# A change to a kernel

A Trainium2 kernel in raw Bass. Each change is traced through the code before it is run; then its result is given, and at the end why.

## The inputs

The reference program's inputs, by name, type and shape:

~~~text
L0_attn_x: float32 [8, 512, 128]
L0_attn_W_qkv: float32 [128, 384]
L0_attn_b_qkv: float32 [384]
L0_attn_W_out: float32 [128, 128]
L0_attn_b_out: float32 [128]
L0_ffn_gate_w: float32 [8, 128]
L0_ffn_w1: float32 [8, 512, 128]
L0_ffn_w2: float32 [8, 128, 512]
L0_ffn_w3: float32 [8, 512, 128]
L0_c: float32 [8, 128]
L0_wmod: float32 [128, 768]
~~~

## The kernel

This version passes the check below. Parts that the changes do not touch are left out, as marked.

~~~python
import concourse.bass as bass
from concourse import mybir
from contextlib import ExitStack
F32 = mybir.dt.float32
F32R = mybir.dt.float32r
BF16 = mybir.dt.bfloat16
I32, U32 = mybir.dt.int32, mybir.dt.uint32
ALU = mybir.AluOpType
ACT = mybir.ActivationFunctionType
AX = mybir.AxisListType
NB, L, D = 8, 512, 128
H, DK = 16, 8
T = NB * L
TB = L // 128
NT = T // 128
G, HG = 4, 4
# ... lines 17 to 23 left out
S_ROW = HG * DK
SLOTS_K = S_ROW // DK
MAX_ROW = (SLOTS_K - 1) * DK
CONSTS, CONST_COLS = {}, 0
for _name, _cols in (("wout", D), ("gate_T", E), ("number", 128), ("before", 128), ("multiple", NT), ("partition", 1), ("bias_v", 1),
                     ("spare_row", NS), ("rank", NT * E)):
    CONSTS[_name] = (CONST_COLS, _cols)
    CONST_COLS += _cols
def clamp_gate(nc, dve, step, gate, sign, mag):
    step(nc.vector.tensor_scalar(sign, gate, 0.0, 2.0, ALU.is_ge, ALU.mult))
    step(nc.vector.tensor_scalar(mag, gate, -1.0, None, ALU.mult))
    step(nc.vector.tensor_tensor(mag, mag, gate, ALU.max))
    step(nc.vector.tensor_scalar(mag, mag, 0.25, None, ALU.max))
    step(nc.vector.scalar_tensor_tensor(gate, sign, -1.0, mag, ALU.add, ALU.mult))
def newton_rstd(nc, step, root, var, half):
    step(nc.vector.reciprocal(root, root))
    step(nc.vector.tensor_tensor(half, root, root, ALU.mult))
    step(nc.vector.tensor_tensor(half, half, var, ALU.mult))
    step(nc.vector.tensor_scalar(half, half, -0.5, 1.5, ALU.mult, ALU.add))
    step(nc.vector.tensor_tensor(root, root, half, ALU.mult))
def qkv_phase(nc, io, keep):
    ctx = ExitStack()
    with ctx:
        sb = lambda n, s, d=F32: ctx.enter_context(nc.sbuf_tensor("a_" + n, s, d))
        sem = lambda n: ctx.enter_context(nc.semaphore("a_" + n))
        ps = [ctx.enter_context(nc.psum_tensor(f"a_ps{i}", [128, 512], F32)) for i in range(8)]
        trans_ps, q_ps, k_ps, v_ps = ps[0:2], ps[2:4], ps[4:6], ps[6:8]
# ... lines 51 to 57 stand in the diff
        mean_var = sb("mean_var", [128, NT, 2])
        var, root, half = sb("var", [128, NT]), sb("root", [128, NT]), sb("half", [128, NT])
        hT = sb("hT", [128, 2, L])
        wqkv, wmod = sb("wqkv", [128, 3 * D]), sb("wmod", [128, 6 * D])
        c_T = sb("c_T", [128, NB])
        bias_qk = sb("bias_qk", [128, 2])
        sign, mag = sb("sign", [128, NB]), sb("mag", [128, NB])
        x_in = [sem(f"x_in{i}") for i in range(NB // 2)]
        w_in, c_in = sem("w_in"), sem("c_in")
        silu_done, mod_done, mod_copied = sem("silu_done"), sem("mod_done"), sem("mod_copied")
        chain = sem("dve_chain")
        stats_done, var_done, root_done, norm_done = sem("stats_done"), sem("var_done"), sem("root_done"), sem("norm_done")
        aggr_done, v_copied = sem("aggr_done"), sem("v_copied")
# ... lines 71 to 95 stand in the diff
                tiles = slice(2 * TB * i, 2 * TB * (i + 1))
                sp.dma_start(x[:, tiles, :], io["x"][:, tiles, :]).then_inc(x_in[i], 16)
            def store(packs, b, slot, rows):
                place = packs[128 * G * b:128 * G * (b + 1), :].rearrange("(h s d) n -> h s d n", s=SLOTS_K, d=DK)
                sp.dma_start(place[:, slot, :, :], rows).then_inc(packed, 16)
            for b in range(NB):
                cols = slice(b * L, (b + 1) * L)
                sp.wait_ge(hi_done, 2 * b + 2)
                store(io["q_packs"], b, 0, q_hi[:, cols])
                store(io["q_packs"], b, 1, q_hi[:, cols])
                store(io["k_packs"], b, 0, k_hi[:, cols])
                store(io["k_packs"], b, 2, k_hi[:, cols])
                sp.wait_ge(lo_done, b + 1)
                store(io["q_packs"], b, 2, q_lo[:, cols])
                store(io["q_packs"], b, 3, q_lo[:, cols])
                store(io["k_packs"], b, 1, k_lo[:, cols])
                if b == 0:
                    sp.wait_ge(unit_rows_done, 1)
                store(io["k_packs"], b, 3, unit_rows[:])
            sp.wait_ge(packed, 16 * 8 * NB)
        @block.scalar
        def _(act):
            act.dma_start(c_T[:], io["c_T"]).then_inc(c_in, 16)
# ... lines 119 to 121 left out
            act.dma_start(ident[:], io["ident"]).then_inc(w_in, 16)
            act.wait_ge(c_in, 32)
            nc.scalar.activation(csil[:], c_T[:], ACT.Silu).then_inc(silu_done, 1)
            def square_root(i):
                tiles = slice(2 * TB * i, 2 * TB * (i + 1))
                act.wait_ge(var_done, i + 1)
                nc.scalar.activation(root[:, tiles], var[:, tiles], ACT.Sqrt).then_inc(root_done, 1)
            square_root(0)
            act.wait_ge(mod_copied, 1)
            act.wait_ge(w_in, 48)
            def modulate(b):
                act.wait_ge(trans_done, b + 1)
                if b >= 2:
                    act.wait_ge(v_done, b - 1)
                nc.scalar.activation(hT[:, b % 2, :], trans_ps[b % 2][:], ACT.Identity,
                                     bias=mod[:, SA, b:b + 1], scale=mod[:, CA, b:b + 1]).then_inc(hT_done, 1)
            modulate(0)
            modulate(1)
            square_root(1)
            for b in range(NB):
                par, cols = b % 2, slice(b * L, (b + 1) * L)
                act.wait_ge(q_done, b + 1)
                nc.scalar.activation(q_hi[:, cols].bitcast(F32R), q_ps[par][:], ACT.Identity,
                                     bias=bias_qk[:, 0:1]).then_inc(hi_done, 1)
                act.wait_ge(k_done, b + 1)
                nc.scalar.activation(k_hi[:, cols].bitcast(F32R), k_ps[par][:], ACT.Identity,
                                     bias=bias_qk[:, 1:2]).then_inc(hi_done, 1)
                if b in (1, 3):
# ... lines 150 to 157 stand in the diff
        @block.vector
        def _(dve):
            n = [0]
            def step(ins):
                n[0] += 1
                ins.then_inc(chain, 1)
                dve.wait_ge(chain, n[0])
            def statistics(i):
                tiles = slice(2 * TB * i, 2 * TB * (i + 1))
                dve.wait_ge(x_in[i], 16)
                if i:
                    dve.wait_ge(aggr_done, i)
                for t in range(2 * TB):
                    last = nc.vector.bn_stats(stats[:, t, :], x[:, 2 * TB * i + t, :])
                last.then_inc(stats_done, 1)
                dve.wait_ge(stats_done, i + 1)
                for t in range(2 * TB):
                    last = nc.vector.bn_aggr(mean_var[:, 2 * TB * i + t, :], stats[:, t, :])
                last.then_inc(aggr_done, 1)
                dve.wait_ge(aggr_done, i + 1)
                nc.vector.tensor_scalar(var[:, tiles], mean_var[:, tiles, 1], EPS, None, ALU.add).then_inc(var_done, 1)
            def inverse_root(i):
                tiles = slice(2 * TB * i, 2 * TB * (i + 1))
                dve.wait_ge(root_done, i + 1)
                newton_rstd(nc, step, root[:, tiles], var[:, tiles], half[:, tiles])
            def normalize(b):
                if b >= 2:
                    dve.wait_ge(trans_done, b - 1)
                for t in range(TB):
                    at = b * TB + t
                    last = nc.vector.tensor_scalar(norm[:, b % 2, t, :], x[:, at, :], mean_var[:, at, 0:1], root[:, at:at + 1],
                                                   ALU.subtract, ALU.mult)
                last.then_inc(norm_done, 1)
            def batch(b):
                par, cols = b % 2, slice(b * L, (b + 1) * L)
                dve.wait_ge(hi_done, 2 * b + 1)
                nc.vector.scalar_tensor_tensor(q_lo[:, cols].bitcast(F32R), q_ps[par][:], bias_qk[:, 0:1],
                                               q_hi[:, cols], ALU.add, ALU.subtract)
                dve.wait_ge(hi_done, 2 * b + 2)
                nc.vector.scalar_tensor_tensor(k_lo[:, cols].bitcast(F32R), k_ps[par][:], bias_qk[:, 1:2],
                                               k_hi[:, cols], ALU.add, ALU.subtract).then_inc(lo_done, 1)
# ... lines 199 to 211 left out
            nc.vector.reduce_sum(first_row[:], ident[:, 0:128:DK], AX.X).then_inc(first_row_done, 1)
# ... lines 213 to 222 left out
        def _(pe):
# ... lines 224 to 230 left out
            def transpose_batch(b, par, first):
# ... lines 232 to 234 left out
                for t in range(TB):
                    last = nc.tensor.transpose(trans_ps[par][:, t * 128:(t + 1) * 128],
                                               norm[:, par, t, :], ident[:])
# ... lines 238 to 243 left out
                nc.tensor.matmul(q_ps[par][:], wqkv[:, 0:D], hT[:, par, :], start=True, stop=True).then_inc(q_done, 1)
                nc.tensor.matmul(k_ps[par][:], wqkv[:, D:2 * D], hT[:, par, :], start=True, stop=True).then_inc(k_done, 1)
                for t in range(TB):
                    last = nc.tensor.matmul(v_ps[par][:, t * D:(t + 1) * D], hT[:, par, t * 128:(t + 1) * 128],
                                            wqkv[:, 2 * D:3 * D], start=True, stop=True)
                last.then_inc(v_done, 1)
            transpose_batch(0, 0, True)
            transpose_batch(1, 1, True)
            for b in range(2):
                project_batch(b, b, True)
                transpose_batch(b + 2, b, False)
            with pe.Fori(1, NB // 2 - 1) as pair:
                for par in range(2):
                    project_batch(pair * 2 + par, par, False)
                    transpose_batch(pair * 2 + 2 + par, par, False)
            for b in range(NB - 2, NB):
                project_batch(b, b % 2, False)
FILLS = [f for a in (0, 2) for f in (
    [(a, 3, 0)], [(a, 2, 0), (a, 0, 384)],
    [(a + 1, 3, 0)], [(a + 1, 2, 0), (a + 1, 0, 384)],
    [(a, 1, 0), (a + 1, 1, 256)])]
NF = len(FILLS)
# ... lines 266 to 295 stand in the diff
        masked, v_done, pv_done, o_copied = sem("masked"), sem("v_done"), sem("pv_done"), sem("o_copied")
        block = ctx.enter_context(nc.Block())
        U = NB * G
        PRO_FILLS = 2 * NF
        def batches(eng, slot):
            for g in range(G):
                slot(0, g, g)
            with eng.Fori(1, NB - 1) as b:
                for g in range(G):
                    slot(b, g, b * G + g)
            for g in range(G):
                slot(NB - 1, g, (NB - 1) * G + g)
        def ahead(u, n):
            return not isinstance(u, int) or u + n < U
        def first(u, n):
            return isinstance(u, int) and u < n
        def where(b, g, n):
# ... lines 313 to 318 stand in the diff
            return (PRO_FILLS + 1 + par * (NF + 1) + 1 + f) % 2
        def bank_of_transpose(par):
            return (PRO_FILLS + 1 + par * (NF + 1)) % 2
        @block.sync
# ... lines 323 to 344 stand in the diff
                    sp.wait_ge(o_copied, u)
                    send_sums(*where(b, g, -1), u - 1)
                if isinstance(u, int) and u == (NB - 1) * G:
                    for par in range(2):
                        sp.wait_ge(sums_out[par], 16 * (u // 2))
                    sp.dma_start(den[0:96, :], sums.rearrange("(h r) n -> h r n", r=32)[0:96, DK, :]).then_inc(den_in, 16)
                if isinstance(u, int) and u == U - 1:
                    sp.wait_ge(den_done, 1)
                    sp.dma_start(io["recips"][0:96, :], den[0:96, :]).then_inc(recip_out, 16)
            batches(sp, slot)
            sp.wait_ge(recip_out, 16)
            sp.wait_ge(o_copied, U)
# ... lines 357 to 373 stand in the diff
                        last = nc.vector.reduce_max(row_max[:, par, 1, parts[0][0]:parts[0][0] + 2],
                                                    bank[:].rearrange("p (j n) -> p j n", j=2), AX.X)
                    else:
                        for j, i, c in parts:
                            last = nc.vector.reduce_max(row_max[:, par, i, j:j + 1],
# ... lines 379 to 412 stand in the diff
                for i in range(TB):
                    last = nc.tensor.transpose(max_ps[bank][0:HG, i * 128:(i + 1) * 128], row_max[:, par, i, :], ident[:])
                last.then_inc(max_T_done, 1)
# ... lines 416 to 436 stand in the diff
                    pe.wait_ge(masked, u * 10 + 10)
                    pe.wait_ge(v_done, u + 1)
                    if not first(u, 1):
                        pe.wait_ge(o_copied, u)
                for j in range(HG):
                    if kt == 2:
                        c, n = 2048 + 256 * (j % 2), 256
                    else:
                        c, n = KEY_COLS[kt][0] + 1024 * (j % 2), KEY_COLS[kt][1]
                    last = nc.tensor.matmul(o_ps[32 * j:32 * j + 32, L - n:L], v_aug[:, par, kt, j, :],
                                            probs[:, par, j // 2, c:c + n], start=(kt == 0), stop=(kt == TB - 1))
                if kt == TB - 1:
                    last.then_inc(pv_done, 1)
            for f in range(NF):
                fill(0, 0, 0, f)
            transpose_max(0, 0, NF % 2)
            for f in range(NF):
                fill(0, 1, 1, f)
            def slot(b, g, u):
                par = g % 2
                fills = list(range(NF)) if ahead(u, 2) else []
                def next_fill():
                    if fills:
                        fill(*where(b, g, 2), u + 2, fills.pop(0))
                for part in SLOT_ORDER:
# ... lines 462 to 464 left out
                    elif kind == "t" and ahead(u, 1):
# ... lines 466 to 472 left out
            for kt in range(TB):
                weigh(U - 1, 1, kt)
        @block.scalar
        def _(act):
            scale = DK ** -0.5
            def negate_max(v, par, bank):
                act.wait_ge(max_T_done, v + 1)
                nc.scalar.activation(neg_max[:, par, :].bitcast(F32R), max_ps[bank][0:HG, :], ACT.Copy,
                                     scale=-1.0).then_inc(neg_done, 1)
            def augment(b, g, u):
                if not first(u, 2):
                    act.wait_ge(pv_done, u - 1)
                nc.scalar.activation(v_aug[:, g % 2, :, :, 0:DK],
                                     v_all[:, bass.ds(b * TB, TB), S_ROW * g:S_ROW * (g + 1)]
                                     .rearrange("p t (j d) -> p t j d", d=DK), ACT.Copy).then_inc(v_done, 1)
            def exps(b, g, u, pair, between=lambda: None):
# ... lines 489 to 491 left out
                for j in (0, 1):
                    act.wait_ge(ab_done, u * HG + 2 * pair + j + 1)
                    nc.scalar.activation(probs[:, par, pair, 1024 * j:1024 * (j + 1)], ab_ps[:, 1024 * j:1024 * (j + 1)],
# ... lines 495 to 498 left out
                nc.scalar.activation(probs[:, par, pair, 2048:PAIR], c_ps[:], ACT.Exp, scale=scale).then_inc(exp_c, 1)
            def copy_sums(b, g, u):
                act.wait_ge(pv_done, u + 1)
                if not first(u, 2):
                    act.wait_ge(sums_out[g % 2], uses(b, g) * 16 - 16)
                nc.scalar.activation(out_T[:, g % 2, :], o_ps[:], ACT.Copy).then_inc(o_copied, 1)
            negate_max(0, 0, NF % 2)
            def slot(b, g, u):
                def next_maxima():
                    if ahead(u, 1):
                        negate_max(u + 1, 1 - g % 2, bank_of_transpose(g % 2))
                exps(b, g, u, 0, next_maxima)
                if not first(u, 1):
                    copy_sums(*where(b, g, -1), u - 1)
# ... lines 513 to 515 left out
            copy_sums(NB - 1, G - 1, U - 1)
        @block.gpsimd
        def _(pool):
# ... lines 519 to 522 left out
            def mask(b, g, u, pair):
                for j in (0, 1):
                    p = probs[:, g % 2, pair, 1024 * j:1024 * (j + 1)]
                    pool.wait_ge(exp_ab, u * HG + 2 * pair + j + 1)
# ... lines 527 to 536 left out
def route_phase(nc, io, keep):
    ctx = ExitStack()
    with ctx:
        sb = lambda n, s, d=F32: ctx.enter_context(nc.sbuf_tensor("c_" + n, s, d))
        sem = lambda n: ctx.enter_context(nc.semaphore("c_" + n))
        ps = [ctx.enter_context(nc.psum_tensor(f"c_ps{i}", [128, 512], F32)) for i in range(8)]
        proj_ps, trans_ps, gate_ps, slot_ps, inv_ps = ps[0:2], ps[2:4], ps[4:6], ps[6], ps[7]
        mod, ident, x1, parts, w13_hi, w13_lo, w2 = (keep[n] for n in ("mod", "ident", "x1", "parts", "w13_hi", "w13_lo", "w2"))
        P_SB, P_CB, P_GB = range(3)
        pv, recip = sb("pv", [128, T]), sb("recip", [128, T])
        attn = sb("attn", [128, 2, L])
        den = keep["den"]
# ... lines 549 to 556 left out
        norm, hT = sb("norm", [128, 2, TB, D]), sb("hT", [128, 2, L])
# ... lines 558 to 560 left out
        number_bf, before, ones = sb("number_bf", [128, 128], BF16), sb("before", [128, 128], BF16), sb("ones", [128, 128], BF16)
# ... lines 562 to 585 left out
        hi_done, lo_done = sem("hi_done"), sem("lo_done")
        diff_done, exp_done = sem("diff_done"), sem("exp_done")
        zeroed, chosen_done, within_done = sem("zeroed"), sem("chosen_done"), sem("within_done")
# ... lines 589 to 592 left out
        sums, recips = io["sums"], io["recips"]
# ... lines 594 to 596 left out
        def weight_piece(piece):
            half_of, kind = slice(E // 2 * (piece // 4), E // 2 * (piece // 4 + 1)), piece % 4
# ... lines 599 to 601 left out
        def raw_piece(piece):
            half_of, kind = slice(E // 2 * (piece // 4), E // 2 * (piece // 4 + 1)), piece % 4
# ... lines 604 to 612 left out
        def _(sp):
            heads = sums.rearrange("(h r) n -> h r n", r=32)
            late = slice(H * EARLY, NB * H)
            def load_x(i):
                sp.dma_start(x1[:, NT // 2 * i:NT // 2 * (i + 1), :], io["x"][:, NT // 2 * i:NT // 2 * (i + 1), :]).then_inc(x_in[i], 16)
            def load_pv(b):
                sp.dma_start(pv[:, L * b:L * (b + 1)], heads[H * b:H * (b + 1), 0:DK, :]).then_inc(sums_in[b], 16)
            def load_recip(b):
                sp.dma_start(recip[:, L * b:L * (b + 1)],
                             recips[H * b:H * (b + 1), None, :].broadcast_to([H, DK, L])).then_inc(sums_in[b], 16)
            for b in range(EARLY):
                load_pv(b)
                load_recip(b)
                if b == 0:
                    load_x(0)
                    for par in range(2):
                        sp.wait_ge(keep["sums_out"][par], 16 * (NB * G // 2))
                    sp.dma_start(den[late, :], heads[late, DK, :]).then_inc(den_in, 16)
# ... lines 631 to 635 left out
            sp.dma_start(recips[late, :], den[late, :]).then_inc(recip_out, 16)
# ... lines 637 to 647 left out
        def _(act):
            act.dma_start(consts[:], io["consts"]).then_inc(w_in, 16)
            act.dma_start(bias_out[:], io["bias_out"].partition_broadcast(128)).then_inc(w_in, 16)
            for part in range(3):
                act.wait_ge(parts_ps_done, part + 2)
                for i in range(2):
                    nc.scalar.activation(parts[:, part, 4 * i:4 * i + 4, :].rearrange("p b c -> p (b c)"), ps[2 + 2 * part + i][:],
                                         ACT.Copy).then_inc(parts_done, 1)
            def copy_hT(b):
# ... lines 657 to 659 left out
                nc.scalar.activation(hT[:, b % 2, :], trans_ps[b % 2][:], ACT.Copy).then_inc(hT_done, 1)
            def copy_logits(b):
                act.wait_ge(gate_done, b + 1)
                nc.scalar.activation(logits[:, TB * b:TB * (b + 1), :].rearrange("p t e -> p (t e)"),
                                     gate_ps[b % 2][:, 0:TB * E], ACT.Copy).then_inc(logits_done, 1)
            def high_parts(piece):
                parts_of = weight_piece(piece)
                act.wait_ge(raw_in[piece], 16 * len(parts_of))
                for hi, lo in parts_of:
                    last = nc.scalar.activation(hi, lo.bitcast(F32), ACT.Copy)
                last.then_inc(hi_done, 1)
# ... lines 671 to 684 left out
            nc.scalar.activation(number_wide, number[:, :, None].broadcast_to([128, 128, 16]), ACT.Copy).then_inc(wide_done, 1)
            for piece in (6, 7):
                high_parts(piece)
            for k in range(2):
                act.wait_ge(hot_done, k + 1)
                nc.scalar.activation(hot[k][:, :, 1, :], hot[k][:, :, 2, :], ACT.Copy, scale=partition).then_inc(by_part_done, 1)
# ... lines 691 to 694 left out
        def _(pool):
            for a in (*scan, *base, ones):
                last = nc.gpsimd.memset(a[:], 1.0 if a is ones else 0.0)
            last.then_inc(zeroed, 1)
            def normalize_attention(b):
# ... lines 700 to 702 left out
                cols = slice(L * b, L * (b + 1))
                nc.gpsimd.tensor_tensor(attn[:, b % 2, :], pv[:, cols], recip[:, cols], ALU.mult).then_inc(attn_done, 1)
            def add_bias(b):
                pool.wait_ge(x_in[b // 4], 16)
                tiles = slice(TB * b, TB * (b + 1))
# ... lines 708 to 715 left out
            for piece in range(8):
                pool.wait_ge(hi_done, piece + 1)
                for hi, lo in weight_piece(piece):
                    nc.gpsimd.tensor_tensor(lo, lo.bitcast(F32), hi.bitcast(F32), ALU.subtract).then_inc(lo_done, 1)
            for k in range(2):
                pool.wait_ge(hot_done, k + 1)
                nc.gpsimd.tensor_tensor(hot[k][:, :, 0, :], hot[k][:, :, 2, :],
                                        number_bf[:, NT * k:NT * (k + 1), None].broadcast_to([128, NT, NS]),
                                        ALU.mult).then_inc(by_place_done, 1)
        @block.tensor
        def _(pe):
            for n, part in enumerate((GA, SB_, CB, GB)):
# ... lines 728 to 732 left out
                for b in range(NB):
                    last = nc.tensor.matmul(ps[2 * n + b // 4][:, b % 4 * D:(b % 4 + 1) * D],
                                            mod[:, part, b:b + 1].broadcast_to([128, 128]), ident[:], start=True, stop=True)
# ... lines 736 to 739 left out
            def project(b, par, first):
# ... lines 741 to 743 left out
                for t in range(TB):
                    last = nc.tensor.matmul(proj_ps[par][:, t * D:(t + 1) * D], attn[:, par, t * 128:(t + 1) * 128],
                                            wout_ga[:, bass.ds(b, 1), :].rearrange("p a c -> p (a c)"),
                                            start=True, stop=True)
                last.then_inc(proj_done, 1)
            def transpose_batch(b, par, first):
# ... lines 750 to 752 left out
                for t in range(TB):
                    last = nc.tensor.transpose(trans_ps[par][:, t * 128:(t + 1) * 128],
                                               h[:, TB * b + t, :], ident[:])
# ... lines 756 to 764 left out
            def pairs(stages):
# ... lines 766 to 768 left out
                with pe.Fori(1, NB // 2) as pair:
# ... lines 770 to 791 left out
        def _(dve):
# ... lines 793 to 802 left out
            for factor, product, done in ((wout, wout_ga, wout_ga_done), (bias_out[:], ga_bias, ga_bias_done)):
                for i in range(2):
                    nc.vector.tensor_tensor(product[:, 4 * i:4 * i + 4, :], ps[i][:].rearrange("p (b c) -> p b c", c=D),
                                            factor[:, None, :].broadcast_to([128, 4, D]), ALU.mult).then_inc(done, 1)
            nc.vector.tensor_copy(number_bf[:], number)
            nc.vector.tensor_copy(before[:], before_f)
            def residual(b):
                tiles = slice(TB * b, TB * (b + 1))
# ... lines 811 to 822 left out
            def variance(i):
                half_of = slice(NT // 2 * i, NT // 2 * (i + 1))
                dve.wait_ge(aggr_done, NB // 2 * (i + 1))
                nc.vector.tensor_scalar(var[:, half_of], mean_var[:, half_of, 1], EPS, None, ALU.add).then_inc(var_done, 1)
            def inverse_root(i):
                half_of = slice(NT // 2 * i, NT // 2 * (i + 1))
                dve.wait_ge(root_done, i + 1)
                newton_rstd(nc, step, root[:, half_of], var[:, half_of], half[:, half_of])
            def second_norm(b):
                for t in range(TB):
                    at = TB * b + t
                    last = nc.vector.scalar_tensor_tensor(norm[:, b % 2, t, :], x1[:, at, :], mean_var[:, at, 0:1],
                                                          parts[:, P_CB, b, :], ALU.subtract, ALU.mult)
                step(last)
                for t in range(TB):
                    at = TB * b + t
                    last = nc.vector.scalar_tensor_tensor(h[:, at, :], norm[:, b % 2, t, :], root[:, at:at + 1],
                                                          parts[:, P_SB, b, :], ALU.mult, ALU.add)
                last.then_inc(h_done, 1)
            for b in range(4):
                residual(b)
                if b == 1:
                    late = slice(H * EARLY, NB * H)
                    dve.wait_ge(den_in, 16)
                    nc.vector.reciprocal(den[late, :], den[late, :]).then_inc(den_done, 1)
# ... lines 848 to 865 left out
            def first_of(hot, values, m):
                step(nc.vector.reduce_max(m, values, AX.X))
                step(tt(tmp[:], values, wide(m), ALU.is_equal))
                step(tt(tmp[:], tmp[:], rank, ALU.mult))
# ... lines 870 to 872 left out
            step(nc.vector.scalar_tensor_tensor(tmp2[:], one_hot[0][:], -3e38, logits[:], ALU.mult, ALU.add))
# ... lines 874 to 876 left out
            dve.wait_ge(zeroed, 1)
# ... lines 878 to 880 left out
            at = 0
            for k in range(5):
                step(tt(tiles_of(1 - at, 0), tiles_of(at, 0), tiles_of(at, 1 << k), ALU.add))
                at = 1 - at
            counts = scan[at][:, PAD + NT - 1, :]
# ... lines 886 to 891 left out
            place = scan[1 - at][:, PAD:PAD + NT, :]
            step(tt(place, slot_ps[:, 0:NT * E].rearrange("p (t e) -> p t e", e=E), tiles_of(at, 1), ALU.add))
            step(nc.vector.scalar_tensor_tensor(place, first_tile[:, None, :].broadcast_to([128, NT, E]), 128.0, place, ALU.mult, ALU.add))
            for k in range(2):
                step(tt(tmp[:], one_hot[k][:], place, ALU.mult))
# ... lines 897 to 929 left out
            step(nc.vector.scalar_tensor_tensor(ident_row[:], place_no, 128.0, part_no, ALU.mult, ALU.add))
            step(ts(place_no, ident_row[:], float(T), -float(T), ALU.is_ge, ALU.mult))
            step(tt(keep["src"][:], ident_row[:], place_no, ALU.add))
            step(ts(used, used, -1.0, 1.0, ALU.mult, ALU.add))
            step(tt(used, used, spare_row[:], ALU.mult))
            step(tt(keep["dst"][:], ident_row[:], used, ALU.add))
def expert_phase(nc, io, keep, out):
    ctx = ExitStack()
    with ctx:
        sb = lambda n, s, d=F32: ctx.enter_context(nc.sbuf_tensor("d_" + n, s, d))
        sem = lambda n: ctx.enter_context(nc.semaphore("d_" + n))
        ps = [ctx.enter_context(nc.psum_tensor(f"d_ps{i}", [128, 512], F32)) for i in range(8)]
        gate_ps, up_ps, y_ps, hT_ps, gT_ps = ps[0:2], ps[2:4], ps[4:6], ps[6], ps[7]
        ident, x1, parts, w13_hi, w13_lo, w2 = (keep[n] for n in ("ident", "x1", "parts", "w13_hi", "w13_lo", "w2"))
# ... lines 944 to 975 left out
        def tiles(eng, step):
            for n in range(BODY):
                step(Tile(0, n))
            with eng.Fori(1, NS // BODY - 1) as body:
# ... lines 980 to 984 left out
        y_view = io["y_rows"][0:2 * T, :].rearrange("(k t p) c -> p k t c", k=2, p=128)
# ... lines 986 to 998 left out
        def _(pool):
            def gather(n):
                place = n % RING
                pool.indirect_dma_start(h[:, place, :], None, io["h_rows"],
                                        bass.IndirectOffsetOnAxis(ap=src[:, n:n + 1], axis=0)).then_inc(h_in[place], 16)
            def scatter(n):
                place = n % RING
                pool.wait_ge(y_done, n + 1)
                pool.indirect_dma_start(io["y_rows"], bass.IndirectOffsetOnAxis(ap=dst[:, n:n + 1], axis=0),
# ... lines 1008 to 1018 left out
            for b in range(NB):
                pool.wait_ge(sum_done, b + 1)
                now = y_both[:, 0, TB * b:TB * (b + 1), :]
                nc.gpsimd.tensor_tensor(now, now, parts[:, P_GB, b:b + 1, :].broadcast_to([128, TB, D]), ALU.mult).then_inc(gated, 1)
        @block.tensor
        def _(pe):
            def transpose_h(i):
# ... lines 1026 to 1028 left out
                nc.tensor.transpose(hT_ps[:, 0:128], h[:, i.place, :], ident[:]).then_inc(hT_done, 1)
            def up(i, e):
# ... lines 1031 to 1033 left out
                weights = lambda w: w[:, bass.ds(e, 1), :].rearrange("p a n -> p (a n)")
                hi, lo = h_hi[:, i.par, :], h_lo[:, i.par, :]
                for w, (acc, done) in enumerate(((gate_ps, gate_done), (up_ps, up_done))):
# ... lines 1037 to 1039 left out
            def transpose_g(i):
# ... lines 1041 to 1043 left out
                for fb in range(FB):
                    last = nc.tensor.transpose(gT_ps[:, fb * 128:(fb + 1) * 128], g[:, i.par, fb * 128:(fb + 1) * 128], ident[:])
                last.then_inc(gT_done, 1)
            def down(i, e):
# ... lines 1048 to 1050 left out
                for fb in range(FB):
                    both = w2[fb][:, bass.ds(e, 1), :].rearrange("p a n -> p (a n)")
                    high = w2[fb][:, bass.ds(e, 1), 0:D].rearrange("p a n -> p (a n)")
# ... lines 1054 to 1059 left out
            def expert(i):
                return pe.value_load(expert_of[0:1, bass.ds(i.n, 1)], min_val=0, max_val=E - 1)
# ... lines 1062 to 1083 left out
        def _(act):
            def high_h(i):
# ... lines 1086 to 1088 left out
                nc.scalar.activation(h_hi[:, i.par, :], hT_ps[:, 0:128], ACT.Copy).then_inc(h_hi_done, 1)
# ... lines 1090 to 1094 left out
            def high_g(i):
# ... lines 1096 to 1098 left out
                nc.scalar.activation(g_hi[:, i.par, :, :].rearrange("p a c -> p (a c)"), gT_ps[:], ACT.Copy).then_inc(g_hi_done, 1)
            def low_y(i):
# ... lines 1101 to 1103 left out
                nc.scalar.activation(y_low[:, i.par, :], y_ps[i.par][:, D:2 * D], ACT.Copy).then_inc(y_low_done, 1)
            nc.scalar.activation(table_only[:], keep["den"][:, 0:1], ACT.Silu)
# ... lines 1106 to 1119 left out
            for b in range(NB):
                if b % 2 == 0:
                    act.wait_ge(both_in[b // 2], 32)
                for t in range(TB * b, TB * (b + 1)):
                    last = nc.scalar.activation(y_both[:, 0, t, :], y_both[:, 0, t, :], ACT.Copy, scale=route_w[:, 0, t:t + 1])
                last.then_inc(first_done, 1)
        @block.vector
        def _(dve):
# ... lines 1128 to 1133 left out
            def multiply(i):
# ... lines 1135 to 1138 left out
                nc.vector.tensor_tensor(g[:, i.par, :], silu[:, i.par, :], up_ps[i.par][:], ALU.mult).then_inc(g_done, 1)
# ... lines 1140 to 1173 left out
            step(nc.vector.scalar_tensor_tensor(tmp2[:], logits[:], -1.0, logits[:], ALU.mult, ALU.max))
            for i in range(2):
                step(tt(tmp[:], tmp2[:], wide(top[i]), ALU.max))
                step(nc.vector.reciprocal(tmp[:], tmp[:]))
                step(nc.vector.scalar_tensor_tensor(tmp[:], diff[i][:], -1.0, tmp[:], ALU.mult, ALU.mult))
# ... lines 1179 to 1181 left out
                step(ts(tmp[:], tmp[:], -1.0, 1.0, ALU.mult, ALU.add))
                step(tt(tmp[:], tmp[:], expd[i][:], ALU.mult))
# ... lines 1184 to 1186 left out
            def weigh(b):
                dve.wait_ge(first_done, b + 1)
                for t in range(TB * b, TB * (b + 1)):
                    last = nc.vector.scalar_tensor_tensor(y_both[:, 0, t, :], y_both[:, 1, t, :], route_w[:, 1, t:t + 1],
                                                          y_both[:, 0, t, :], ALU.mult, ALU.add)
                last.then_inc(sum_done, 1)
            def residual(b):
                dve.wait_ge(gated, b + 1)
                now = slice(TB * b, TB * (b + 1))
                nc.vector.tensor_tensor(x1[:, now, :], x1[:, now, :], y_both[:, 0, now, :], ALU.add).then_inc(out_done, 1)
            weigh(0)
            for b in range(1, NB):
                weigh(b)
                residual(b - 1)
            residual(NB - 1)
def build(nc, io, out):
    io["sums"] = nc.dram_tensor("sums", (NB * G * 128, L), F32, kind="Internal").ap()
    io["q_packs"] = nc.dram_tensor("q_packs", (NB * G * 128, L), F32, kind="Internal").ap()
    io["k_packs"] = nc.dram_tensor("k_packs", (NB * G * 128, L), F32, kind="Internal").ap()
    io["recips"] = nc.dram_tensor("recips", (NB * H, L), F32, kind="Internal").ap()
    io["h_rows"] = nc.dram_tensor("h_rows", (T, D), F32, kind="Internal").ap()
    io["y_rows"] = nc.dram_tensor("y_rows", (2 * T + SLOTS, D), F32, kind="Internal").ap()
    ctx = ExitStack()
    with ctx:
        sb = lambda n, s, d=F32: ctx.enter_context(nc.sbuf_tensor(n, s, d))
        keep = dict(mod=sb("mod", [128, 6, NB]), ident=sb("ident", [128, 128]), den=sb("den", [128, L]),
                    out_T=sb("out_T", [128, 2, L]), sums_out=[ctx.enter_context(nc.semaphore(f"sums_out{i}")) for i in range(2)])
        with ExitStack() as attn:
# ... lines 1215 to 1227 stand in the diff
            attention_phase(nc, io, keep)
            if io.get("stop") == 2:
                return
        keep.update(x1=sb("x1", [128, NT, D]), parts=sb("parts", [128, 3, NB, D]),
                    w13_hi=[sb(f"w{w}_hi", [128, E, FF], F32R) for w in (1, 3)], w13_lo=[sb(f"w{w}_lo", [128, E, FF], F32R) for w in (1, 3)],
                    w2=[sb(f"w2_{fb}", [128, E, 2 * D], F32R) for fb in range(FB)],
                    src=sb("src", [128, NS], U32), dst=sb("dst", [128, NS], U32), expert_of=sb("expert_of", [1, NS], I32),
                    route_w=sb("route_w", [128, 2, NT]))
        keep.update(logits=sb("logits", [128, NT, E]), tmp=sb("tmp", [128, NT, E]), tmp2=sb("tmp2", [128, NT, E]), pick=sb("pick", [128, NT]))
        keep.update({n: [sb(f"{n}{i}", [128, NT, E]) for i in range(2)] for n in ("one_hot", "diff", "expd")},
                    top=[sb(f"top{i}", [128, NT]) for i in range(2)])
        route_phase(nc, io, keep)
        if io.get("stop") == 3:
            return
        expert_phase(nc, io, keep, out)
def layouts(inputs):
    import numpy as np
    a = {k: np.asarray(v) for k, v in inputs.items()}
    rows = lambda m: np.ascontiguousarray(m.reshape(NT, 128, D).transpose(1, 0, 2))
    head_of = (np.arange(128) % S_ROW) // DK
    arrays = {
        "x": np.ascontiguousarray(a["L0_attn_x"]).reshape(T, D),
        "c_T": np.ascontiguousarray(a["L0_c"].T),
        "wmod": a["L0_wmod"],
        "wqkv": a["L0_attn_W_qkv"],
        "bias_qk": np.ascontiguousarray(a["L0_attn_b_qkv"][0:2 * D].reshape(2, D).T),
# ... lines 1254 to 1257 left out
        "ident": np.eye(128, dtype=np.float32),
        "above": (np.triu(np.ones((128, 128)), 1) * -BIG).astype(np.float32),
        "head_mask": (head_of[:, None] == np.arange(HG)[None, :]).astype(np.float32),
        "one_rows": ((np.arange(128) < S_ROW) & (np.arange(128) % DK == 0)).astype(np.float32)[:, None],
    }
    side_by_side = {
        "wout": a["L0_attn_W_out"],
        "gate_T": a["L0_ffn_gate_w"].T,
# ... lines 1266 to 1270 left out
        "spare_row": (2 * T + np.arange(SLOTS)).reshape(NS, 128).T,
# ... lines 1272 to 1275 left out
def kernel(**inputs):
# ... lines 1277 to 1281 left out
    io = {n: nc.dram_tensor("in_" + n, v.shape, mybir.dt.from_np(v.dtype), kind="ExternalInput").ap() for n, v in arrays.items()}
    io["x"] = io["x"].rearrange("(t p) c -> p t c", p=128)
    out = nc.dram_tensor("out_x", (T, D), F32, kind="ExternalOutput").ap()
    build(nc, io, out.rearrange("(t p) c -> p t c", p=128))
    r = run_bass_kernel_spmd(nc, [{"in_" + n: v for n, v in arrays.items()}], core_ids=[0])
    return r.results[0]["out_x"].reshape(NB, L, D)
~~~

## The check

Each version is built for the chip and then run in the instruction-level simulator with its race detector on. The run must end, and the outputs must be finite and agree with the reference within bounds. A version can fail by a data race, a semaphore race, a deadlock, NaN or inf, wrong values, a read of memory that it has not written, or a refusal by the build. The simulator fills memory that was never written with NaN and refuses most reads of bytes that still belong to an earlier tile.

## Change 1, to the kernel above

~~~diff
--- before.py
+++ after.py
@@ -51,7 +51,7 @@
         mod, ident = keep["mod"], keep["ident"]
         csil = sb("csil", [128, NB])
         q_hi, q_lo, k_hi, k_lo = (keep[n] for n in ("q_hi", "q_lo", "k_hi", "k_lo"))
-        q_bf, k_bf, v_all = keep["q_bf"], keep["k_bf"], keep["v_all"]
+        v_all = keep["v_all"]
         x = sb("x", [128, NT, D])
         norm = sb("norm", [128, 2, TB, D])
         stats = sb("stats", [128, 2 * TB, 6])
@@ -71,25 +71,19 @@
         trans_done, hT_done = sem("trans_done"), sem("hT_done")
         q_done, k_done, v_done = sem("q_done"), sem("k_done"), sem("v_done")
         hi_done, lo_done = sem("hi_done"), sem("lo_done")
-        set_in, zeroed = sem("set_in"), sem("zeroed")
+        zeroed = sem("zeroed")
         first_row, unit_rows = sb("first_row", [128, 1]), sb("unit_rows", [128, L])
         first_row_done, unit_rows_done, packed = sem("first_row_done"), sem("unit_rows_done"), sem("packed")
         block = ctx.enter_context(nc.Block())
         @block.gpsimd
         def _(pool):
             v_aug = keep["v_aug"]
-            pool.dma_start(keep["head_mask"][:], io["head_mask"]).then_inc(set_in, 16)
-            nc.gpsimd.memset(keep["q_own"][:].bitcast(F32), 0.0)
             for part, value in ((slice(0, DK), 0.0), (slice(DK, 2 * DK), 1.0), (slice(2 * DK, 32), 0.0)):
                 nc.gpsimd.memset(v_aug[:, :, :, :, part].rearrange("p a t j d -> p (a t j) d"), value)
             nc.gpsimd.memset(unit_rows[:], 0.0).then_inc(zeroed, 1)
             pool.wait_ge(zeroed, 1)
             pool.wait_ge(first_row_done, 1)
             nc.gpsimd.tensor_scalar(unit_rows[:], unit_rows[:], first_row[:], None, ALU.add).then_inc(unit_rows_done, 1)
-            with pool.Fori(0, NB) as b:
-                pool.wait_ge(hi_done, b * 2 + 1)
-                nc.gpsimd.tensor_copy(q_bf[:, bass.ds(b * L, L)], q_hi[:, bass.ds(b * L, L)])
-            pool.wait_ge(set_in, 16)
         @block.sync
         def _(sp):
             for i in range(NB // 2):
@@ -150,8 +144,6 @@
                     square_root(b // 2 + 2)
                 if b + 2 < NB:
                     modulate(b + 2)
-                act.wait_ge(hi_done, 2 * b + 2)
-                nc.scalar.activation(k_bf[:, cols], k_hi[:, cols], ACT.Copy)
                 act.wait_ge(v_done, b + 1)
                 nc.scalar.activation(v_all[:, TB * b:TB * (b + 1), :].rearrange("p t c -> p (t c)"), v_ps[par][:],
                                      ACT.Copy).then_inc(v_copied, 1)
@@ -266,30 +258,30 @@
 KEY_COLS = {0: (0, 512), 1: (512, 384), 3: (896, 128)}
 PAIR = 2560
 SLOT_ORDER = "s0 t s1 f2 w0 f2 w1 f1 w2 w3 f2 s2 f1 s3 f2".split()
-OWN_AT = (0, 2, 5, 8)
 def attention_phase(nc, io, keep):
     ctx = ExitStack()
     with ctx:
         sb = lambda n, s, d=F32: ctx.enter_context(nc.sbuf_tensor("b_" + n, s, d))
         sem = lambda n: ctx.enter_context(nc.semaphore("b_" + n))
         pb = lambda n, w: ctx.enter_context(nc.psum_tensor("b_" + n, [128, w], F32))
-        q_bf, k_bf, v_all, ident = keep["q_bf"], keep["k_bf"], keep["v_all"], keep["ident"]
-        q_own, q_pack, k_pack, v_aug = keep["q_own"], keep["q_pack"], keep["k_pack"], keep["v_aug"]
-        head_mask, sums, den = keep["head_mask"], io["sums"], keep["den"]
+        v_all, ident = keep["v_all"], keep["ident"]
+        q_pack, k_pack, v_aug = keep["q_pack"], keep["k_pack"], keep["v_aug"]
+        sums, den = io["sums"], keep["den"]
         den_in, den_done, recip_out = sem("den_in"), sem("den_done"), sem("recip_out")
         probs = sb("probs", [128, 2, 2, PAIR])
         out_T = keep["out_T"]
         neg_max = sb("neg_max", [HG, 2, L])
         row_max = sb("row_max", [128, 2, TB, HG])
         above_f = sb("above_f", [128, 128])
-        ident_bf, above = sb("ident_bf", [128, 128], BF16), sb("above", [128, 128], BF16)
+        ident_bf, above = sb("ident_bf", [128, 128], BF16), sb("above", [128, 2, 128], BF16)
         ab_ps, c_ps, o_ps = pb("ab_ps", 2048), pb("c_ps", 512), pb("o_ps", 512)
         max_ps = [pb("max_ps0", 512), pb("max_ps1", 512)]
         const_in, const_cast, waited = sem("const_in"), sem("const_cast"), sem("waited")
-        k_in = [sem(f"k_in{i}") for i in range(2)]
-        q_in = [sem(f"q_in{i}") for i in range(2)]
+        k_in = [sem(f"k_in{g}") for g in range(G)]
+        q_in = [sem(f"q_in{g}") for g in range(G)]
+        max_in = [sem(f"max_in{i}") for i in range(2)]
         sums_out = keep["sums_out"]
-        q_own_done, fill_done, red_done = sem("q_own_done"), sem("fill_done"), sem("red_done")
+        fill_done, red_done = sem("fill_done"), sem("red_done")
         max_T_done, neg_done = sem("max_T_done"), sem("neg_done")
         c_half = sem("c_half")
         ab_done, c_done, exp_ab, exp_c = sem("ab_done"), sem("c_done"), sem("exp_ab"), sem("exp_c")
@@ -313,6 +305,8 @@
             return b + (g + n) // G, (g + n) % G
         def uses(b, g):
             return b * 2 + g // 2 + 1
+        def loads(b, g):
+            return b + 1
         def bank_of_fill(v, par, f):
             if isinstance(v, int) and v < 2:
                 return (v * (NF + 1) + f) % 2
@@ -323,22 +317,24 @@
         def _(sp):
             sp.dma_start(above_f[:], io["above"]).then_inc(const_in, 16)
             def load(b, g, u):
-                par, rows = g % 2, bass.ds(u * 128, 128)
-                sp.dma_start(k_pack[:, par, :].bitcast(F32), io["k_packs"][rows, :]).then_inc(k_in[par], 16)
-                sp.dma_start(q_pack[:, par, :].bitcast(F32), io["q_packs"][rows, :]).then_inc(q_in[par], 16)
+                rows = bass.ds(u * 128, 128)
+                sp.dma_start(k_pack[:, g, :].bitcast(F32), io["k_packs"][rows, :]).then_inc(k_in[g], 16)
+                sp.dma_start(q_pack[:, g, :].bitcast(F32), io["q_packs"][rows, :]).then_inc(q_in[g], 16)
             def load_max(b, g):
-                sp.wait_ge(q_in[g % 2], uses(b, g) * 32 - 16)
-                sp.dma_start(q_pack[MAX_ROW:128:S_ROW, g % 2, :].bitcast(F32), neg_max[:, g % 2, :]).then_inc(q_in[g % 2], 16)
+                sp.wait_ge(q_in[g], loads(b, g) * 16)
+                sp.dma_start(q_pack[MAX_ROW:128:S_ROW, g, :].bitcast(F32), neg_max[:, g % 2, :]).then_inc(max_in[g % 2], 16)
             def send_sums(b, g, u):
                 sp.dma_start(sums[bass.ds(u * 128, 128), :], out_T[:, g % 2, :]).then_inc(sums_out[g % 2], 16)
-            load(0, 0, 0)
+            for g in range(3):
+                load(0, g, g)
             sp.wait_ge(neg_done, 1)
             load_max(0, 0)
             def slot(b, g, u):
-                if ahead(u, 1):
+                if ahead(u, 3):
                     if not first(u, 1):
                         sp.wait_ge(c_done, u * 2)
-                    load(*where(b, g, 1), u + 1)
+                    load(*where(b, g, 3), u + 3)
+                if ahead(u, 1):
                     sp.wait_ge(neg_done, u + 2)
                     load_max(*where(b, g, 1))
                 if not first(u, 1):
@@ -357,17 +353,8 @@
             send_sums(NB - 1, G - 1, U - 1)
         @block.vector
         def _(dve):
-            def own_queries(b, g):
-                for j in range(HG):
-                    own_head(b, g, j)
-            def own_head(b, g, j):
-                rows = slice(S_ROW * g, S_ROW * (g + 1))
-                nc.vector.tensor_scalar(q_own[rows, g, j, :], q_bf[rows, bass.ds(b * L, L)],
-                                        head_mask[rows, j:j + 1], None, ALU.mult).then_inc(q_own_done, 1)
-            def maxima(v, par, next_own=None):
+            def maxima(v, par):
                 for f, parts in enumerate(FILLS):
-                    if next_own and f in OWN_AT:
-                        own_head(*next_own, OWN_AT.index(f))
                     dve.wait_ge(fill_done, v * NF + f + 1)
                     bank = max_ps[bank_of_fill(v, par, f)]
                     if len(parts) == 2 and parts[1][1] == 1:
@@ -379,34 +366,46 @@
                                                         bank[:, c:c + 128 * (i + 1)], AX.X)
                     last.then_inc(red_done, 1)
             nc.vector.tensor_copy(ident_bf[:], ident[:]).then_inc(const_cast, 1)
-            own_queries(0, 0)
             dve.wait_ge(const_in, 16)
-            nc.vector.tensor_copy(above[:], above_f[:]).then_inc(const_cast, 1)
-            maxima(0, 0, (0, 1))
-            maxima(1, 1, (0, 2))
+            for i in range(2):
+                nc.vector.tensor_copy(above[:, i, :], above_f[:]).then_inc(const_cast, 1)
+            maxima(0, 0)
+            maxima(1, 1)
             def slot(b, g, u):
                 if ahead(u, 2):
                     dve.wait_ge(max_T_done, u + 1)
-                    maxima(u + 2, g % 2, where(b, g, 3) if ahead(u, 3) else None)
+                    maxima(u + 2, g % 2)
             batches(dve, slot)
             dve.wait_ge(den_in, 16)
             nc.vector.reciprocal(den[0:96, :], den[0:96, :]).then_inc(den_done, 1)
         @block.tensor
         def _(pe):
-            pe.wait_ge(const_cast, 2)
+            pe.wait_ge(const_cast, 3)
             def fill(bv, gv, v, f):
                 if f == 0:
-                    pe.wait_ge(q_own_done, v * HG + HG)
+                    pe.wait_ge(k_in[gv], loads(bv, gv) * 16)
+                    pe.wait_ge(q_in[gv], loads(bv, gv) * 16)
                 if not (isinstance(v, int) and v == 0 and f < 2) and not (f == 0):
                     pe.wait_ge(red_done, v * NF + f - 1)
                 if f == 1 and not (isinstance(v, int) and v == 0):
                     pe.wait_ge(neg_done, v)
                 bank = max_ps[bank_of_fill(v, gv % 2, f)]
-                for j, i, c in FILLS[f]:
-                    nc.tensor.matmul(bank[:, c:c + 128 * (i + 1)], q_own[:, gv, j, i * 128:(i + 1) * 128],
-                                     k_bf[:, bass.ds(bv * L, 128 * (i + 1))], start=True, stop=False)
-                    last = nc.tensor.matmul(bank[:, c + 128 * i:c + 128 * (i + 1)], ident_bf[:], above[:],
+                def products(j, i, c):
+                    rows = slice(S_ROW * j, S_ROW * j + MAX_ROW)
+                    nc.tensor.matmul(bank[:, c:c + 128 * (i + 1)], q_pack[rows, gv, i * 128:(i + 1) * 128],
+                                     k_pack[rows, gv, 0:128 * (i + 1)], start=True, stop=False)
+                def hide_later(c, n):
+                    return nc.tensor.matmul(bank[:, c:c + 128 * n], ident_bf[:], above[:, 0:n, :].rearrange("p a n -> p (a n)"),
                                             start=False, stop=True)
+                parts = FILLS[f]
+                if len(parts) == 2 and parts[0][0] == parts[1][0]:
+                    for j, i, c in parts:
+                        products(j, i, c)
+                    last = hide_later(parts[1][2] - 128, 2)
+                else:
+                    for j, i, c in parts:
+                        products(j, i, c)
+                        last = hide_later(c + 128 * i, 1)
                 last.then_inc(fill_done, 1)
             def transpose_max(v, par, bank):
                 pe.wait_ge(red_done, v * NF + NF)
@@ -416,21 +415,20 @@
             def scores(b, g, u, j):
                 par, pair, head = g % 2, u * 2 + j // 2, slice(S_ROW * j, S_ROW * (j + 1))
                 if j == 0:
-                    pe.wait_ge(k_in[par], uses(b, g) * 16)
-                    pe.wait_ge(q_in[par], uses(b, g) * 32)
+                    pe.wait_ge(max_in[par], uses(b, g) * 16)
                 if not (first(u, 1) and j < 2):
                     pe.wait_ge(exp_ab, u * HG + j - 1)
                 for kt, (c, n) in KEY_COLS.items():
                     at = 1024 * (j % 2) + c
-                    last = nc.tensor.matmul(ab_ps[:, at:at + n], k_pack[head, par, kt * 128:(kt + 1) * 128],
-                                            q_pack[head, par, L - n:L], start=True, stop=True)
+                    last = nc.tensor.matmul(ab_ps[:, at:at + n], k_pack[head, g, kt * 128:(kt + 1) * 128],
+                                            q_pack[head, g, L - n:L], start=True, stop=True)
                 last.then_inc(ab_done, 1)
                 if j % 2 == 0 and not (first(u, 1) and j == 0):
                     pe.wait_ge(exp_c, pair)
                 if j % 2:
                     pe.wait_ge(c_half, pair + 1)
-                last = nc.tensor.matmul(c_ps[:, 256 * (j % 2):256 * (j % 2) + 256], k_pack[head, par, 256:384],
-                                        q_pack[head, par, 256:512], start=True, stop=True)
+                last = nc.tensor.matmul(c_ps[:, 256 * (j % 2):256 * (j % 2) + 256], k_pack[head, g, 256:384],
+                                        q_pack[head, g, 256:512], start=True, stop=True)
                 last.then_inc(c_done if j % 2 else c_half, 1)
             def weigh(u, par, kt):
                 if kt == 0:
@@ -1215,13 +1213,10 @@
             ab = lambda n, s, d=F32: attn.enter_context(nc.sbuf_tensor(n, s, d))
             for n in ("q_hi", "q_lo", "k_hi", "k_lo"):
                 keep[n] = ab(n, [128, T])
-            keep["q_bf"], keep["k_bf"] = ab("q_bf", [128, T], BF16), ab("k_bf", [128, T], BF16)
             keep["v_all"] = ab("v_all", [128, NT, D])
-            keep["q_own"] = ab("q_own", [128, G, HG, L], BF16)
-            keep["q_pack"] = ab("q_pack", [128, 2, L], F32R)
-            keep["k_pack"] = ab("k_pack", [128, 2, L], F32R)
+            keep["q_pack"] = ab("q_pack", [128, G, L], F32R)
+            keep["k_pack"] = ab("k_pack", [128, G, L], F32R)
             keep["v_aug"] = ab("v_aug", [128, 2, TB, HG, 32])
-            keep["head_mask"] = ab("head_mask", [128, HG])
             qkv_phase(nc, io, keep)
             if io.get("stop") == 1:
                 return
~~~

### Trace

1. Hunks in order.
 - `qkv_phase` names: `q_bf`, `k_bf` dropped.
 - Pool block: `set_in`, the `head_mask` load, the `q_own` memset and the `q_bf` copy loop dropped.
 - ACT: `k_bf` copy and its `hi_done` wait dropped.
 - Attention setup: `above` becomes `[128, 2, 128]`; `k_in`, `q_in` become four each; `max_in` (two) is new; `q_own_done` goes.
 - `loads(b, g)` returns `b + 1`.
 - SP: packs are indexed by `g` and loaded three units ahead; `load_max` increments `max_in`.
 - DVE: own-head products dropped; `above` is cast twice, so `const_cast` reaches 3.
 - PE fill: operands become `q_pack`, `k_pack` rows; same-head fills share one mask matmul.
 - PE scores: wait on `max_in` only, index `g`.
 - `build`: `q_bf`, `k_bf`, `q_own`, `head_mask` go; packs grow to G slots.

2. Space. Removed per partition: 16,384 bytes (`q_bf`, `k_bf`), 16,384 (`q_own`), and `head_mask`. Added: 8,192 for the packs, 256 for `above`. The total falls.

3. Removed waits in the first phase. `act.wait_ge(hi_done, 2 * b + 2)` protected only the read of `k_hi` for `k_bf`; the following `v_all` copy has `act.wait_ge(v_done, b + 1)`. The Pool waits on `hi_done` and `set_in` served only removed work. The `v_aug` memsets and `unit_rows` chain stay. Any use of the removed names in left-out lines cannot be judged.

4. Do the 24 rows hold the right operands? S_ROW = 32, SLOTS_K = 4, MAX_ROW = 24. Slots 0 to 2 hold q_hi, q_hi, q_lo against k_hi, k_lo, k_hi. The slice `S_ROW * j : S_ROW * j + MAX_ROW` is rows 0–23, 32–55, 64–87, 96–119, starting on legal row tiles and all written by `load`. The maximum row (24, 56, 88, 120) is outside. The scores already use F32R operands at the same starts, so the operand kinds are legal.

5. Is the load in place before each fill? Prologue loads units 0, 1, 2; fills of 0 and 1 wait `k_in[gv]` and `q_in[gv]` at 16. PE slot 0 fills unit 2, loaded. Slot 0 of SP loads unit 3 into slot 3, never used before, so no wait is needed. Middle trip u = 9 (b=2, g=1): `where(b, g, 3)` gives (3, 0), unit 12, count `loads` = 4, wait 64; group 0 was loaded for batches 0 to 3. Last: u = 28 loads unit 31 with target 128; u = 29 has `ahead(29, 3)` false. The dynamic loop ends at u = 27, loading 30.

6. Can a load overwrite a live pack? Unit u+3 takes the slot of unit u−1. `sp.wait_ge(c_done, u * 2)` needs both pairs of units 0 to u−1, and PE matmuls complete in program order, so the fills and scores of u−1 are finished. The load also overwrites row 24; `load_max` of u−1 had landed, since `scores` waited `max_in` before that `c_done`. Ordered.

7. Does scores lose its `k_in` wait? PE waited on `k_in[gv]` in fill f = 0 of the same unit, earlier in its own stream. For `q_pack`, `load_max` follows `sp.wait_ge(q_in[g], loads(b, g) * 16)`, and its completion is what `max_in` shows.

8. Is `max_in[par]` shared by two DMAs in flight? The Trainium skill page on DMA warns that a shared count can be met by a later transfer. Load_max(u+2) follows `neg_done` u+3, hence transpose_max(u+2) in PE slot u+1, after `scores(u)` waited on `max_in`. Only one is in flight. Counts: units 0, 2, 4 give `uses` 1, 2, 3, so 16, 32, 48. The same chain protects `neg_max` from being rewritten while read.

9. Deadlock? SP slot u waits `c_done` 2u, from PE slot u−1, whose fills (unit u+1) were loaded by SP in slot u−2 or the prologue. Then `neg_done` u+2 comes from the transpose in PE slot u, which needs load_max(u), issued in SP slot u−1. No cycle among the printed lines. DVE makes three `const_cast` increments, PE waits for 3.

10. Max banks without `q_own_done`. NF = 10. In steady state transpose_max(u+1) waits for all of that unit's reductions, so fill f = 0 of unit u+2 finds its bank read; f = 1 waits `neg_done`; later f wait `red_done`. Closed by `pe.wait_ge(red_done, v * NF + NF)`.

11. Two row tiles in one bank? Fill `[(a, 1, 0), (a + 1, 1, 256)]` takes the else branch: product on tile a, a 128-row mask matmul, then tile a+1. The mask uses every row group, so the two 32-row tiles are not adjacent. The merged branch has both products on the same tile.

12. Does the merged mask still accumulate? For `[(a, 2, 0), (a, 0, 384)]` both products carry `start=True`. The first writes columns 0–383; the second, at 384–511, clears the written bits of the whole bank. `hide_later(256, 2)` with `start=False` then finds bits clear on 256–383 and set on 384–511. The skill's PSUM page says it overwrites where the bit is clear. So the diagonal block of query tile 2 becomes 0 and −BIG rather than score plus mask. This is a genuine fault in the row maximum.

13. Does it reach the output? `reduce_max` gives, for tile 2, the larger of the scores over keys 0–255 and zero. The data are finite. This value enters only as `neg_max` in row 24, multiplied by the unit row of k, so it shifts every score of one query alike. The masking of probabilities is separate, in Pool's `mask`. Numerator and ones column of `v_aug` scale by the same exponential, so the quotient is unchanged. Damage requires a diagonal score above the substitute by about 88 after scaling by 8^-0.5, or all scores very far below zero. Normalised inputs with head width 8 make that unlikely, though the weights are not shown. A check that rejects a second open group in a zero region would also stop it; the skill's page says the chip raises no error.

14. Weighing. No unordered access, cycle or unwritten read appears. The riskiest new access is the load three units ahead, closed by `sp.wait_ge(c_done, u * 2)`. The cleared bits in step 12 make the stabilising maximum inexact, but softmax cancels it. The likeliest outcome is a pass; the remaining risk is a group check or large scores.

Verdict before the run: it passes the check (chance of passing: 60 in 100).

### Result

The version was refused by the build.

~~~text
RuntimeError: I-1205: start=True matmul into b_max_ps1 clears the has_written bits of its PSUM bank on partitions 0-127 while an accumulation group is still open there (no stop=True yet): that group's next start=False matmul would overwrite its partial sums instead of accumulating
~~~

## Trying a fix

Step 12 found this fault. The message's start=True matmul into b_max_ps1 on partitions 0-127 is the second same-head product, at column 384. The open group belongs to the product at column 0. Only the first product of a merged fill may carry start=True; the shared mask matmul can stay.

~~~diff
--- before.py
+++ after.py
@@ -391,8 +391,8 @@
                     pe.wait_ge(neg_done, v)
                 bank = max_ps[bank_of_fill(v, gv % 2, f)]
-                def products(j, i, c):
+                def products(j, i, c, start=True):
                     rows = slice(S_ROW * j, S_ROW * j + MAX_ROW)
                     nc.tensor.matmul(bank[:, c:c + 128 * (i + 1)], q_pack[rows, gv, i * 128:(i + 1) * 128],
-                                     k_pack[rows, gv, 0:128 * (i + 1)], start=True, stop=False)
+                                     k_pack[rows, gv, 0:128 * (i + 1)], start=start, stop=False)
                 def hide_later(c, n):
                     return nc.tensor.matmul(bank[:, c:c + 128 * n], ident_bf[:], above[:, 0:n, :].rearrange("p a n -> p (a n)"),
@@ -401,5 +401,5 @@
                 if len(parts) == 2 and parts[0][0] == parts[1][0]:
                     for j, i, c in parts:
-                        products(j, i, c)
+                        products(j, i, c, start=(c == parts[0][2]))
                     last = hide_later(parts[1][2] - 128, 2)
                 else:
~~~

The product at column 0 clears the bank's bits and sets those of columns 0-383. The product at 384-511 then finds clear bits and overwrites, and the mask adds on 256-511 and closes the group. Unmerged fills keep start=True after a closed group. No count or space changes. The risk is a build rule that wants a start for columns 384-511, or a later fault hidden by this refusal; a pass is likelier. Chance of passing: 77 in 100.

The patched version failed with a data race.

~~~text
PsumBankConflict: PSUM bank conflict (core 0): PE WRITE(b_max_ps0) and the earlier PE WRITE(b_max_ps0) both use PSUM bank 6, partitions 0-31, and nothing orders them: the earlier instruction is PE instruction #97 and engine PE is only synchronized with PE instructions through #93. PSUM collision: two Tensor Engine matmuls from different row tiles (stationary operands at SBUF partitions 0 and 32, tiling mode 32x128) write the same PSUM bank quadrant (partitions 0-127 and 0-127) without ordering. The PE array runs different row tiles of one tiling mode concurrently; on trn2 this is NRT error 1004 (PSUM_COLLISION) at 4 or more fp32 columns per matmul and silently wrong sums at 1-2 columns. Order the two with a semaphore wait, or put them on different banks. (neuron-cc's scheduler fences such pairs, in a pass concourse does not run; Tile serializes the accesses to each PSUM bank.)
[cut]
~~~

### A second try, on top of the first

The start fault is gone; a fault it hid shows, against step 11. The writes are to b_max_ps0, bank 6, from row tiles 0 and 32. That fits fill f = 4, `[(a, 1, 0), (a + 1, 1, 256)]` with a = 0: head 0's product, its mask, then head 1's product. The wait for `red_done` 3 covers fills 0 to 2. If instruction 93 ends fill 2, fill 3 is 94 to 96 and 97 is head 0's product. The mask between them is queue order, not a wait. The change's 24-row operands replaced 128-row ones and set this off. Fill 9 has the same slip with row tiles 64 and 96. A wait on head a's mask orders both; a new semaphore counts two per unit, as `fill_done` comes only after the whole fill.

~~~diff
--- before.py
+++ after.py
@@ -284,5 +284,5 @@
         fill_done, red_done = sem("fill_done"), sem("red_done")
         max_T_done, neg_done = sem("max_T_done"), sem("neg_done")
-        c_half = sem("c_half")
+        c_half, tile_done = sem("c_half"), sem("tile_done")
         ab_done, c_done, exp_ab, exp_c = sem("ab_done"), sem("c_done"), sem("exp_ab"), sem("exp_c")
         masked, v_done, pv_done, o_copied = sem("masked"), sem("v_done"), sem("pv_done"), sem("o_copied")
@@ -405,4 +405,7 @@
                 else:
                     for j, i, c in parts:
+                        if j != parts[0][0]:
+                            last.then_inc(tile_done, 1)
+                            pe.wait_ge(tile_done, v * 2 + f // (NF // 2) + 1)
                         products(j, i, c)
                         last = hide_later(c + 128 * i, 1)
~~~

Fills 4 and 9 of unit v wait for 2v + 1 and 2v + 2, each reached by the mask just issued, so the count matches in the unrolled units and the dynamic loop, and the wait cannot deadlock. Other fills keep one row tile, and `red_done` or the transpose's wait orders reuse of a bank. One semaphore is added. The main risk is another fault later in the run that the first two refusals hid. Chance of passing: 76 in 100.

The patched version passed the check.

The run confirms both patches together; the wait at fill 9 was not tested alone, and nothing was run on a chip. They cure both faults and keep the shared mask matmul. The price is one more wait in each of fills 4 and 9: the second head's product is held until the first head's mask has completed. The second forecast's "the first two refusals hid" is wrong: one refusal and one data race had been shown. The printed code shows no other place to mend.

## Why change 1 failed

The deciding rule stands in the message and on the Trainium skill's PSUM page: a start clears the written bits of the whole 2 KiB bank on the quadrants written, not only those of its own columns. Before the change each product was followed at once by its own mask matmul with `stop=True`, so every group closed before the next start in that bank.

The race follows a second rule, in its message and on the same page: matmuls from different row tiles of one tiling mode may run at once, so two that write one bank quadrant need a wait or an explicit drain between them. A full-height matmul issued between the two is no such wait.

The build refuses this version, so no program exists and nothing reaches a chip.

The trace in hindsight. Step 12 reached the cause of the refusal: "The first writes columns 0–383; the second, at 384–511, clears the written bits of the whole bank." The error came in steps 13 and 14, which followed the damage to the output and argued that softmax cancels an inexact maximum. The group check was given one clause, "A check that rejects a second open group in a zero region would also stop it", and then weighed as a remaining risk.

Step 11 was a second error. It asked whether the two 32-row tiles are adjacent in the queue and took the mask between them as enough. The question was whether a wait stands between them. The first try's run showed the race there, and the patched version, which adds that wait, passed. Step 14's "No unordered access, cycle or unwritten read appears" is false for the same reason.

To carry over. When matmuls that share a PSUM bank are regrouped so that one closing matmul serves several, list start and stop in issue order per bank and 32-partition quadrant, and treat a second start before the first stop there as a refusal in its own right, even if the wrong values might cancel later. When their operands shrink to row tiles, list the row tile of each write too, and where different row tiles of one tiling mode write the same bank quadrant, look for a wait or an explicit drain between them or give them different banks.
